# A change to a kernel

A Trainium2 kernel in raw Bass. Each change is traced through the code before it is run; then its result is given, and at the end why.

## The inputs

From the reference program:

~~~python
kernel_name = 'mk_vit_tower_d1_tok_img1024_r4_061dac'
~~~

The reference program's inputs, by name, type and shape:

~~~text
x: float32 [32, 3, 96, 96]
L0_tok_W: float32 [256, 768]
L0_tok_b: float32 [256]
L0_tok_cls_token: float32 [1, 1, 256]
L0_tok_pos_enc: float32 [1, 37, 256]
L0_attn_Wq: float32 [256, 256]
L0_attn_Wk: float32 [256, 256]
L0_attn_Wo: float32 [256, 256]
L0_attn_U_b: float32 [256, 64]
L0_attn_V_b: float32 [256, 64]
L0_attn_W_b: float32 [256, 64]
L0_attn_bias_b: float32 [256]
L0_attn_U_t: float32 [256, 64]
L0_attn_V_t: float32 [256, 64]
L0_attn_W_t: float32 [256, 64]
L0_attn_X_t: float32 [256, 64]
L0_attn_bias_t: float32 [256]
L0_attn_alpha: float32 []
L0_ffn_w_router: float32 [256, 8]
L0_ffn_b_router: float32 [8]
L0_ffn_w1: float32 [8, 256, 1024]
L0_ffn_b1: float32 [8, 1024]
L0_ffn_w2: float32 [8, 1024, 256]
L0_ffn_b2: float32 [8, 256]
~~~

## The kernel

This version passes the check below. Parts that the changes do not touch are left out, as marked.

~~~python
import concourse.bass as bass
from concourse import mybir
from contextlib import ExitStack
import numpy as np
B, CH, IMG, PATCH = 32, 3, 96, 16
NP_ = IMG // PATCH
T = NP_ * NP_ + 1
N = B * T
D = 256
KD = D // 128
R = 64
NE, F = 8, 1024
KF = F // 128
CAP = max(1, int(1.25 * N / NE))
SLOT_TILES = 2
PAIRS = KF // 2
SL = CAP + CAP % 2
ST = 96
SIZES = [min(ST, SL - s * ST) for s in range(SLOT_TILES)]
TT = 128
NT = -(-N // TT)
LAST = N - (NT - 1) * TT
KP = CH * PATCH * PATCH // 128
GROUPS = [(0, 3), (3, 3), (6, 2), (8, 2)]
HEADS = [(0, 3), (3, 3), (6, 4)]
HELD = 1
PICKS = [range(1), range(1, 6), range(6, NT)]
BRIDGES = {('slots', 2): 2}
WARM_UP = 6
CHOICES = [(0, 3), (3, 3), (6, 4)]
ENDS = [0] + [-(-(t0 + n) * TT // T) for t0, n in HEADS[:2]] + [B]
PATCHES = list(zip(ENDS[:-1], ENDS[1:]))
NP2 = T - 1
FIRST = PATCHES[0][1] * NP2
PIECES = [(0, 1), (1, 3), (3, KP)]
SPLIT = (1, 2)
INSIDE = KP // 2 - 1
WIDTHS = [min(N, (t0 + n) * TT) - t0 * TT for t0, n in HEADS]
WIDE = max(PATCHES[g][1] - PATCHES[g][0] for g in SPLIT) * NP2
EPS = 1e-5
VECS = T + 4
READ = NE + 1
HALF = D // 2
ROW = D + READ
STRIDES = {3: ROW, 2: 512}
FLOOR = -87.5
SC = NE * SLOT_TILES
PARTS = 3
ID_SUM = 2
ID_PARTS = ID_SUM + 1
EVEN_ROWS = 16
NOWHERE = 1000.0
def layout(*widths):
    ends = np.cumsum(widths)
    return [slice(int(e - w), int(e)) for w, e in zip(widths, ends)]
C_WR1, C_ID, C_WR0, C_SCALE, C_NEG, C_IOTA, C_IDS, C_TRASH, C_EPS = layout(
    READ, 128, READ, T, TT, SL + 1, ID_SUM * NT, SC, 1)
A_WQ, A_WK, A_WO, A_V, A_W, A_U, A_X = layout(KD * D, KD * D, KD * D, KD * 2 * R, KD * 2 * R,
                                              KD * (2 * R + 1), KD * 2 * R)
V_VEC, V_B1, V_B2, V_WR, V_ALPHA, V_BR = layout(KD * VECS, NE * KF, NE * KD, KD * NE, 1, NE)
def constants():
# ... lines 62 to 73 left out
    return c
def even_runs(rows):
    whole = rows // EVEN_ROWS * EVEN_ROWS
    return [(0, whole), (whole, rows)] if whole < rows else [(0, rows)]
def blocks(a):
    return a.reshape(-1, 128, a.shape[-1]).transpose(1, 0, 2).reshape(128, -1)
def vit_block(nc, first, patches, const, vectors, attn, w1, w2, b2_rows, xrows, out):
    f32r = mybir.dt.float32r
    f32, bf16, i32, u32 = mybir.dt.float32, mybir.dt.bfloat16, mybir.dt.int32, mybir.dt.uint32
    ALU, ACT, AX = mybir.AluOpType, mybir.ActivationFunctionType, mybir.AxisListType
    with ExitStack() as ctx:
        def sb(name, shape, dt=f32):
            return ctx.enter_context(nc.sbuf_tensor(name, shape, dt))
        def sem(name):
            return ctx.enter_context(nc.semaphore(name))
# ... lines 89 to 95 left out
        def wide(ap, k=KD):
            return ap.rearrange("p (k n) -> p k n", k=k)
        def grid(row, tiles, k, n, p=TT):
            return row.rearrange("p (a b n) -> p a b n", a=1, b=1).broadcast_to((p, tiles, k, n))
        def spread(per_choice, tiles, n, p=TT):
            return per_choice.rearrange("p t (k a) -> p t k a", a=1).broadcast_to((p, tiles, 2, n))
# ... lines 102 to 122 left out
        prod = sb("prod", [128, N])
        xn = sb("xn", [TT, NT, D])
        h2 = sb("h2", [TT, NT, D + 2 * READ])
        onehot = sb("onehot", [TT, NT, SL])
        rows_in = [sb(f"rows_in{q}", [ST, SLOT_TILES, D]) for q in range(2)]
        def held(i, k):
            return first_t[:, :, :].rearrange("p k d -> p (k d)")[:, i * SL:(i + k) * SL].rearrange("p (k s) -> p k s", k=k)
# ... lines 130 to 132 left out
        def in_parts(n):
            return [wide(flat_parts[:, i * KD * WIDTHS[n]:(i + 1) * KD * WIDTHS[n]]) for i in range(2)]
# ... lines 135 to 145 left out
        m_h, m_l = (sb(n, [128, 3, KD, 2 * R], f32r) for n in ("m_h", "m_l"))
        uw = sb("uw", [128, ROW])
        u_scale = sb("u_scale", [128, 1])
        bias_o = sb("bias_o", [128, KD])
# ... lines 150 to 167 left out
        which = sb("which", [TT, NT, 8], u32)
# ... lines 169 to 196 left out
        ps = ctx.enter_context(nc.psum_tensor("ps", [128, 8 * 512], f32))
        def bank(b):
            return ps[:, b * 512:(b + 1) * 512]
        UP_BANKS = (0, 1, 2, 3)
        IN_BANK = 5
        MARKS_BANK = 6
        DOWN_BANKS = (4, 7)
# ... lines 204 to 214 left out
        psum_filled = sem("psum_filled")
        dve_drained = sem("dve_drained")
        act_drained = sem("act_drained")
        dve_step = sem("dve_step")
        var_ready, std_ready = sem("var_ready"), sem("std_ready")
        squared = sem("squared")
        stats1_ready, stats2_ready = sem("stats1_ready"), sem("stats2_ready")
        rows_stored = [sem(f"rows_stored{g}") for g in range(len(GROUPS))]
        out_stored = sem("out_stored")
        added = sem("added")
# ... lines 225 to 229 left out
        w2_in = [sem(f"w2_in{q}") for q in range(2)]
        first_w1_in, first_w2_in = sem("first_w1_in"), sem("first_w2_in")
        onehot_ready, picked = sem("onehot_ready"), sem("picked")
        slots_placed, slots_found = sem("slots_placed"), sem("slots_found")
        places_known, rows_marked = sem("places_known"), sem("rows_marked")
        marks_ready, marks_looked, src_ready, dst_ready = (
            sem(n) for n in ("marks_ready", "marks_looked", "src_ready", "dst_ready"))
        gathered = [sem(f"gathered{q}") for q in range(2)]
        in_turned, buf_ready, half_ready = sem("in_turned"), sem("buf_ready"), sem("half_ready")
        up_done, hid_ready, down_done, out_t_ready = (
            sem(n) for n in ("up_done", "hid_ready", "down_done", "out_t_ready"))
        out_turned, out_s_ready = sem("out_turned"), sem("out_s_ready")
        logits_read, biases_ready = sem("logits_read"), sem("biases_ready")
        slots_known = sem("slots_known")
        w2_high, w2_split = sem("w2_high"), sem("w2_split")
        hid_high, hid_split, low_read = sem("hid_high"), sem("hid_split"), sem("low_read")
        prepared = sem("prepared")
        last_b2_in = sem("last_b2_in")
        A, B_, C, E = range(len(GROUPS))
        UNITS = [("proj", A, 0), ("mac", 0, 2), ("uw", 0, 1), ("norm1", A, 0), ("proj", B_, 3), ("uw2", 0, 1),
                 ("norm1", B_, 3), ("xn_t", A, 1), ("proj", C, 2), ("a", A, 0), ("norm1", C, 1), ("xn_t", B_, 3),
                 ("zc", A, 2), ("zc", B_, 3), ("xn_t", C, 1), ("a", B_, 2), ("z", C, 0), ("zc", C, 0), ("norm2", A, 3),
                 ("a", C, 1), ("norm2", B_, 2), ("norm2", C, 3), ("slots", 0, 0), ("norm2", E, 1), ("pick", 0, 2), ("slots", 1, 0),
                 ("pick", 1, 2), ("slots", 2, 1), ("pick", 2, 2)]
        PLACE = {(kind, n): u for u, (kind, n) in enumerate(unit[:2] for unit in UNITS if unit[0] != "pick")}
        PICK_SLOT = 2
        HALVES_BEFORE = {("z", C): A}
        DVE_ORDER = [("proj", A), ("uw", 0), ("proj", B_), ("stats1", B_), ("xn_low", A), ("rstd1", B_), ("proj", C),
                     ("stats1", C), ("xn_low", B_), ("rstd1", C), ("sums", A), ("sums", B_), ("xn_low", C), ("prod", A),
                     ("prod", B_), ("sums", C), ("prod", C), ("rstd2", A), ("choose", 0), ("place", 0), ("count", 0),
                     ("rstd2", B_), ("choose", 1), ("rstd2", C),
                     ("place", 1), ("rstd2", E), ("choose", 2), ("below", 0), ("place", 2), ("count", 1), ("count", 2)]
        ACT_ORDER = [("mac", 0), ("root1", A), ("norm1", A), ("uw2", 0), ("m_high", 0), ("xn_high", A), ("root1", B_),
                     ("norm1", B_), ("xn_high", B_), ("root1", C), ("norm1", C), ("xn_high", C), ("keep2", A),
                     ("squares2", A), ("root2", A), ("keep2", B_),
                     ("squares2", B_), ("root2", B_), ("keep2", C), ("squares2", C), ("root2", C), ("keep2", E),
                     ("squares2", E), ("root2", E), ("rows2", C), ("rows2", E), ("exp", 0)]
        POOL_ROWS = (A, B_)
        POOL_TILES = 3
        STORE_ORDER = [("keep2", A), ("keep2", B_), ("rows2", A), ("keep2", C), ("rows2", B_), ("keep2", E), ("rows2", C),
                       ("rows2", E)]
        EARLY = [("stats1", A), ("rstd1", A)]
        LAST_READ = {"proj": "proj", "uw": "uw", "uw2": "uw2", "z": "sums", "zc": "sums", "xn_t": "xn_low", "a": "prod", "slots": "count",
                     "norm2": "keep2", "mac": "mac", "norm1": "norm1"}
        def last_read(kind, n):
            return LAST_READ[kind], n
        READS = [last_read(kind, n) for kind, n, _ in UNITS if kind != "pick"]
        READS += [step for step in ACT_ORDER if step[0] == "rows2"]
        DVE_READS = [step for step in DVE_ORDER if step in READS]
        ACT_READS = [step for step in ACT_ORDER if step in READS]
        def drained(eng, kind, n):
            done(eng, last_read(kind, n))
        def done(eng, step):
            if step[0] == "rows2" and step[1] in POOL_ROWS:
                eng.wait_ge(rows_made, POOL_ROWS.index(step[1]) + 1)
            elif step in DVE_READS:
                eng.wait_ge(dve_drained, DVE_READS.index(step) + 1)
            else:
                eng.wait_ge(act_drained, ACT_READS.index(step) + 1)
        def nth(order, kinds, step):
            return [s for s in (EARLY if order is DVE_ORDER else []) + order if s[0] in kinds].index(step) + 1
        def slot(kind, n):
            s = next(unit[2] for unit in UNITS if unit[:2] == (kind, n))
            return ps[:, s * 1024:(s + 1) * 1024]
        def slots_at(n):
            at = n % 2 * 512
            return slot("slots", n)[0:TT, at:at + CHOICES[n][1] * NE]
        pick_slot = wide(ps[:, PICK_SLOT * 1024:(PICK_SLOT + 1) * 1024])[:, :, 0:SL]
        def filled(eng, kind, n):
            eng.wait_ge(psum_filled, PLACE[kind, n] + 1)
            return slots_at(n) if kind == "slots" else slot(kind, n)
        def rows_of(t):
            return TT if t < NT - 1 else LAST
        def patch_cols(g):
            a, b = PATCHES[g]
            return KP * (a * NP2 - FIRST), KP * (b * NP2 - FIRST)
        def row_start(n, i):
            return i * STRIDES[GROUPS[n][1]]
        def tile_parts(a, b):
            return [(TT, a, b)] if b < NT else [(TT, a, NT - 1), (LAST, NT - 1, NT)]
        def head_of(g):
            return min(g, C)
        def head_cols(h):
            t0, n = HEADS[h]
            return t0 * TT, min(N, (t0 + n) * TT)
        def patch_width(g):
            return (PATCHES[g][1] - PATCHES[g][0]) * NP2
        def raw_patches(g):
            return wide(patch_t[:, slice(*patch_cols(g))], KP)
        def halves(row):
            return row.rearrange("p (h d) -> p h d", h=2)
        def both_halves(row):
            return row[:, 0:2 * (HALF + READ)].rearrange("p (h d) -> p h d", h=2)[:, :, 0:HALF]
        def normal_rows(eng, g):
            t0, n = GROUPS[g]
            for t in range(t0, t0 + n):
                r = rows_of(t)
                dst, src = halves(xn[0:r, t]), both_halves(h2[0:r, t])
                mul, add = rstd[0:r, NT + t:NT + t + 1], nmr[0:r, NT + t:NT + t + 1]
                if g in POOL_ROWS:
                    ins = eng.tensor_scalar(dst, src, mul, add, ALU.mult, ALU.add)
                else:
                    ins = eng.activation(dst, src, ACT.Identity, bias=add, scale=mul)
            return ins
        block = ctx.enter_context(nc.Block())
        @block.sync
        def _(sp):
# ... lines 337 to 346 left out
            def load_w1(e, into, landed):
                sp.dma_start(into, w1[e].rearrange("(k p) f -> p k f", p=128)).then_inc(landed, 16)
            def load_w2(e, into, landed):
                sp.dma_start(into, w2[e].rearrange("(k p) d -> p k d", p=128)).then_inc(landed, 16)
# ... lines 351 to 356 left out
            for s, size in enumerate(SIZES):
                sp.dma_start(out[N + s * ST:N + s * ST + size], zeros[0:size, :]).then_inc(out_stored, 16)
            def store_rows(dram, rows, t0, n, stored):
                whole = n - (t0 + n == NT)
                for a, b in even_runs(TT):
                    sp.dma_start(dram[t0 * TT:(t0 + whole) * TT].rearrange("(t p) d -> p t d", p=TT)[a:b],
                                 rows[a:b, t0:t0 + whole]).then_inc(stored, 16)
                if whole < n:
                    for a, b in even_runs(LAST):
                        sp.dma_start(dram[N - LAST + a:N - LAST + b], rows[a:b, NT - 1]).then_inc(stored, 16)
            drained(sp, "uw", 0)
            drained(sp, "mac", 0)
# ... lines 369 to 372 left out
            for step in STORE_ORDER:
                if step[0] == "rows2":
                    done(sp, step)
                    store_rows(xrows, xn, *GROUPS[step[1]], rows_stored[step[1]])
                elif step[0] == "keep2":
                    done(sp, step)
                    for h in range(2):
                        at = h * (HALF + READ)
                        store_rows(out[:, h * HALF:(h + 1) * HALF], h2[:, :, at:at + HALF], *GROUPS[step[1]], out_stored)
            def load_behind(e, q):
                sp.wait_ge(up_done, (e - 1) * PAIRS)
                load_w1(e, w1_s[q], w1_in[q])
                sp.wait_ge(down_done, (e - 1) * KD)
                load_w2(e, w2_s[q], w2_in[q])
# ... lines 387 to 395 left out
        def _(pool):
# ... lines 397 to 401 left out
            def by_image(ap):
                return ap.rearrange("p (b t) -> p b t", t=T)
            images = by_image(same_image[:, :])
            pool.memset(images[:, :, 0:1], 0.0).then_inc(pool_set, 1)
            pool.memset(images[:, :, 1:T], 1.0).then_inc(pool_set, 1)
            pool.memset(h2[:, NT - 1, HALF:HALF + READ], 0.0).then_inc(pool_set, 1)
            pool.memset(squares[:, NT - 1:NT], 0.0).then_inc(pool_set, 1)
            pool.memset(xn[:, NT - 1], 0.0).then_inc(pool_set, 1)
            pool.memset(at_p[:, NT - 1], 0.0).then_inc(pool_set, 1)
            pool.wait_ge(const_in, 16)
            pool.tensor_copy(by_image(z_s[:, :]), scale.rearrange("p (b t) -> p b t", b=1).broadcast_to((128, B, T))
                             ).then_inc(pool_step, 1)
            def add_bias(n):
                c0, c1 = head_cols(n)
                drained(pool, "proj", n)
                for k in range(KD):
                    ins = pool.tensor_scalar(hb_t[:, k, c0:c1], h_t[:, k, c0:c1], bias_o[:, k:k + 1], None, ALU.add)
                ins.then_inc(biased, 1)
# ... lines 420 to 426 left out
            pool.wait_ge(m_split, 3)
            add_bias(B_)
            add_bias(C)
            pool.wait_ge(biased, len(HEADS))
            for n in range(len(HEADS)):
                c0, c1 = head_cols(n)
                pool.wait_ge(z_summed, nth(DVE_ORDER, ("sums",), ("sums", n)))
                pool.tensor_tensor(z_s[R:, c0:c1], z_run[R:, c0:c1], z_s[R:, c0:c1], ALU.mult).then_inc(pool_step, 1)
                pool_steps += 1
# ... lines 436 to 439 left out
            def make_rows(n):
                pool.wait_ge(stats2_ready, nth(DVE_ORDER, ("rstd2",), ("rstd2", n)))
                normal_rows(pool, n).then_inc(rows_made, 1)
            make_rows(A)
            make_rows(B_)
            pool.wait_ge(slots_placed, 1)
            for t in range(POOL_TILES):
# ... lines 447 to 449 left out
            def gather(e, q):
                if e > SLOT_TILES:
                    pool.wait_ge(in_turned, e - 2)
                for s in range(SLOT_TILES):
                    c = e * SLOT_TILES + s
                    pool.indirect_dma_start(
                        out=rows_in[q][0:SIZES[s], s, :], out_offset=None, in_=xrows[:, :],
                        in_offset=bass.IndirectOffsetOnAxis(ap=src_row[0:SIZES[s], c:c + 1], axis=0),
                    ).then_inc(gathered[q], 16)
            def add_out(e, q):
                if e == 0:
                    pool.wait_ge(out_stored, 16 * (len(SIZES) + 2 * (len(GROUPS) * len(even_runs(TT)) + len(even_runs(LAST)))))
                else:
                    pool.wait_ge(added, e * 16 * SLOT_TILES)
                pool.sem_inc(out_free, 1)
                for s in range(SLOT_TILES):
# ... lines 466 to 471 left out
                    ).then_inc(added, 16)
            for g, (t0, n) in enumerate(GROUPS):
                pool.wait_ge(rows_stored[g], 16 * (len(even_runs(TT)) + (t0 + n == NT) * len(even_runs(LAST))))
            pool.memset(spare[:, :], 0.0)
            pool.wait_ge(src_ready, 1)
            gather(1, 1)
            gather(2, 0)
            pool.wait_ge(dst_ready, 1)
            for e in range(1, NE):
                add_out(e - 1, (e - 1) % 2)
                if e + 2 < NE:
                    gather(e + 2, e % 2)
            add_out(NE - 1, (NE - 1) % 2)
        @block.scalar
        def _(act):
            def copy(dst, src):
                return act.activation(dst, src, ACT.Copy)
            def take_roots(kind, g):
                base = 0 if kind == "root1" else NT
                if kind == "root1":
                    act.wait_ge(var_ready, nth(DVE_ORDER, ("stats1",), ("stats1", g)))
                    for r, a, b in tile_parts(HEADS[g][0], sum(HEADS[g])):
                        ins = act.activation(std[0:r, a:b], mv[0:r, a:b, 1], ACT.Sqrt, bias=eps_col[0:r])
                else:
                    act.wait_ge(squared, nth(ACT_ORDER, ("squares2",), ("squares2", g)))
                    a, b = GROUPS[g][0], sum(GROUPS[g])
                    ins = act.activation(std[:, base + a:base + b], squares[:, a:b], ACT.Sqrt, bias=eps_col, scale=1.0 / D)
                ins.then_inc(std_ready, 1)
            def keep2(n):
                t0, c = GROUPS[n]
                p = filled(act, "norm2", n)
                for r, a, b in tile_parts(t0, t0 + c):
                    at = row_start(n, a - t0)
                    if b - a == 1:
                        ins = copy(h2[0:r, a, 0:ROW], p[0:r, at:at + ROW])
                    else:
                        rows = p[0:r, at:at + row_start(n, b - a)].rearrange("p (t d) -> p t d", t=b - a)
                        ins = copy(h2[0:r, a:b, 0:ROW], rows[:, :, 0:ROW])
                ins.then_inc(act_drained, 1)
            def sum_squares(g):
                done(act, ("keep2", g))
                drained(act, "xn_t", head_of(g))
                t0, n = GROUPS[g]
                for t in range(t0, t0 + n):
                    r = rows_of(t)
                    ins = act.activation(halves(xn[0:r, t]), both_halves(h2[0:r, t]), ACT.Square,
                                         bias=h2[0:r, t, HALF + NE:HALF + READ], scale=-1.0,
                                         accum_out=squares[0:r, t:t + 1])
                ins.then_inc(squared, 1)
            def norm1(g):
                p = slot("norm1", g)
                t0, n = HEADS[g]
                for i in range(n):
                    t = t0 + i
                    r = rows_of(t)
                    ins = act.activation(xn[0:r, t], p[0:r, i * D:(i + 1) * D], ACT.Identity,
                                         bias=nmr[0:r, t:t + 1], scale=rstd[0:r, t:t + 1])
                ins.then_inc(act_drained, 1)
            def rows2(g):
                act.wait_ge(stats2_ready, nth(DVE_ORDER, ("rstd2",), ("rstd2", g)))
                normal_rows(act, g).then_inc(act_drained, 1)
            act.wait_ge(pool_set, 2)
            act.activation(idle[:, :], zeros[0:1, 0:1], ACT.Sqrt)
            for i, (a, b) in enumerate(PIECES):
                act.wait_ge(first_in[i], 16)
                copy(tok_h[:, a:b], tok_wt[:, a:b]).then_inc(tok_high, 1)
            def patches_high(g, inside=None):
                act.wait_ge(patch_in[g], 16)
                for k in range(KP):
                    if g != SPLIT[0] and k < KP - 1:
                        act.wait_ge(patch_used, (SPLIT.index(g) - 1) * (KP - 1) + k + 1)
                    elif g != SPLIT[0]:
                        act.wait_ge(psum_filled, PLACE["proj", g - 1] + 1)
                    copy(patch_h[:, k, 0:patch_width(g)], raw_patches(g)[:, k]).then_inc(patch_high, 1)
                    if k == inside:
                        act.wait_ge(const_in, 16)
                        take_roots("root1", A)
            patches_high(SPLIT[0])
            for kind, n in ACT_ORDER:
                if kind == "mac":
                    p = filled(act, kind, n)
                    copy(m_a[:, :, :], p[:, 0:256].rearrange("p (k r) -> p k r", k=KD))
                    copy(m_c[:, :, :], p[:, 256:512].rearrange("p (k r) -> p k r", k=KD)).then_inc(act_drained, 1)
                    patches_high(SPLIT[1], inside=INSIDE + 1)
                elif kind in ("root1", "root2"):
                    if (kind, n) != ("root1", A):
                        take_roots(kind, n)
                elif kind == "m_high":
                    drained(act, "mac", 0)
                    for m, factor in enumerate((m_a, m_c, xt_pad)):
                        copy(m_h[:, m], factor[:, :, :]).then_inc(m_high, 1)
                elif kind == "norm1":
                    if n == C:
                        act.wait_ge(pool_set, 10)
                    act.wait_ge(stats1_ready, nth(DVE_ORDER, ("rstd1",), ("rstd1", n)))
                    norm1(n)
                elif kind == "xn_high":
                    p = filled(act, "xn_t", n).rearrange("p (k s) -> p k s", k=KD)
                    copy(xn_parts[n][0], p[:, :, 0:WIDTHS[n]]).then_inc(xn_high, 1)
                elif kind == "squares2":
                    sum_squares(n)
                elif kind == "keep2":
                    keep2(n)
                elif kind == "rows2":
                    rows2(n)
                elif kind == "uw2":
                    p = filled(act, kind, n)
                    act.wait_ge(dve_step, 1)
                    act.activation(uw[:, :], p[:, 0:ROW], ACT.Copy, scale=u_scale[:, 0:1]).then_inc(act_drained, 1)
                elif kind == "exp":
                    act.wait_ge(below_ready, 1)
                    act.activation(expd[:, :, :], below[:, :, :], ACT.Exp).then_inc(exp_ready, 1)
            act.activation(idle[:, :], eps_col[0:1], ACT.Gelu)
            act.wait_ge(picked, KD)
            copy(buf_t[0][:, 1:], pick_slot[:, 1:]).then_inc(half_ready, 1)
            act.wait_ge(places_known, 1)
            act.activation(row_marks, at_q, ACT.Copy, scale=ids[:, 0:1]).then_inc(rows_marked, 1)
            def hidden(e, q, pair):
                if pair == 0:
                    act.wait_ge(biases_ready, e + 1)
                act.wait_ge(up_done, e * PAIRS + pair + 1)
                for f in (2 * pair, 2 * pair + 1):
                    ins = act.activation(hid[:, f, :], bank(UP_BANKS[pair])[:, (f % 2) * SL:(f % 2 + 1) * SL], ACT.Gelu,
                                         bias=b1_cur[q][:, f:f + 1])
                ins.then_inc(hid_ready, 1)
            def split_w2_high(e, q):
                act.wait_ge(w2_in[q], 8 * (e + q))
                for pair in range(PAIRS):
                    f = slice(2 * pair, 2 * pair + 2)
                    copy(w2_h[q][:, f], w2_s[q][:, f]).then_inc(w2_high, 1)
            def read_low(e):
                for k in range(KD):
                    act.wait_ge(down_done, e * KD + k + 1)
                    copy(out_low[:, k], bank(DOWN_BANKS[k])[:, SL:2 * SL]).then_inc(low_read, 1)
            def weigh(e, q):
                act.wait_ge(out_turned, e + 1)
                act.wait_ge(coef_ready, e + 1)
                act.wait_ge(out_free, e + 1)
                for s, size in enumerate(SIZES):
                    ins = act.activation(out_s[q][0:size, s, :], bank(6)[0:size, s * D:(s + 1) * D], ACT.Copy,
                                         scale=coef_cur[q][0:size, s:s + 1])
                ins.then_inc(out_s_ready, 1)
# ... lines 614 to 630 left out
        def _(dve):
            steps = [0]
            def step(ins):
                steps[0] += 1
                ins.then_inc(dve_step, 1)
                dve.wait_ge(dve_step, steps[0])
            def stats1(g):
                t0, n = HEADS[g]
                p = filled(dve, "norm1", g)
                for i in range(n):
                    r = rows_of(t0 + i)
                    ins = dve.bn_stats(bn[0:r, t0 + i], p[0:r, i * D:(i + 1) * D])
                step(ins)
                for i in range(n):
                    ins = dve.bn_aggr(mv[0:rows_of(t0 + i), t0 + i], bn[0:rows_of(t0 + i), t0 + i])
                ins.then_inc(var_ready, 1)
            def spread_rows(kind, g):
                base = 0 if kind == "rstd1" else NT
                dve.wait_ge(std_ready, nth(ACT_ORDER, ("root1", "root2"), ("root1" if kind == "rstd1" else "root2", g)))
                t0, c = (HEADS if kind == "rstd1" else GROUPS)[g]
                parts = tile_parts(t0, t0 + c) if kind == "rstd1" else [(TT, t0, t0 + c)]
                for r, a, b in parts:
                    ins = dve.reciprocal(rstd[0:r, base + a:base + b], std[0:r, base + a:base + b])
                step(ins)
                if kind == "rstd2":
                    for r, a, b in parts:
                        for t in range(a, b):
                            dve.scalar_tensor_tensor(logit[0:r, t], h2[0:r, t, HALF:HALF + NE], rstd[0:r, NT + t:NT + t + 1],
                                                     b_router_s[0:r], ALU.mult, ALU.add)
                for r, a, b in parts:
                    mean = mv[0:r, a:b, 0] if kind == "rstd1" else h2[0:r, a:b, HALF + NE]
                    ins = dve.scalar_tensor_tensor(nmr[0:r, base + a:base + b], mean, -1.0,
                                                   rstd[0:r, base + a:base + b], ALU.mult, ALU.mult)
                ins.then_inc(stats1_ready if kind == "rstd1" else stats2_ready, 1)
            dve.wait_ge(vec_in, 16)
            dve.wait_ge(pool_set, 7)
# ... lines 667 to 672 left out
            def set_bias():
                dve.wait_ge(attn_in, 16)
                dve.scalar_tensor_tensor(u_cat[:, :, 2 * R], vec_t[:, :, T + 3], alpha_s, vec_t[:, :, T + 2],
                                         ALU.mult, ALU.add).then_inc(bias_ready, 1)
# ... lines 677 to 681 left out
            def patches_low(g, stats_behind=None, rest_behind=None):
                for k in range(KP):
                    dve.wait_ge(patch_high, SPLIT.index(g) * KP + k + 1)
                    w = patch_width(g)
                    dve.tensor_tensor(patch_l[:, k, 0:w], raw_patches(g)[:, k], patch_h[:, k, 0:w], ALU.subtract
                                      ).then_inc(patch_split, 1)
                    if k == stats_behind:
                        stats1(A)
                    if k == rest_behind:
                        spread_rows("rstd1", A)
            def set_prefix():
                dve.wait_ge(const_in, 16)
                dve.tensor_copy(neg_prefix[:, :], cst[0:TT, C_NEG]).then_inc(prepared, 1)
            def per_token(c, n):
                return c.rearrange("p (t a) -> p t a", a=1).broadcast_to((TT, NT, n))
            def choose(g):
                t0, n = CHOICES[g]
                tiles = range(t0, t0 + n)
                ts = slice(t0, t0 + n)
                top1 = top2[:, ts, 0:1].broadcast_to((TT, n, NE))
                dve.wait_ge(stats2_ready, max(nth(DVE_ORDER, ("rstd2",), ("rstd2", m)) for m, (first, _) in enumerate(GROUPS)
                                              if first in tiles))
                for t in tiles:
                    ins = dve.max(top2[:, t], logit[:, t])
                step(ins)
                dve.scalar_tensor_tensor(floored[:, ts], top1, FLOOR, logit[:, ts], ALU.add, ALU.max)
                step(dve.scalar_tensor_tensor(top2[:, ts, 1], top2[:, ts, 0], FLOOR, top2[:, ts, 1], ALU.add, ALU.max))
                for t in tiles:
                    ins = dve.max_index(which[:, t], top2[:, t], floored[:, t])
                step(ins)
                step(dve.tensor_tensor(is_one[:, ts], grid(iota_slot[:, 0:NE], n, 2, NE), spread(which[:, ts, 0:2], n, NE),
                                       ALU.is_equal))
                dve.tensor_tensor(chosen[:, ts], is_one[:, ts, 0], is_one[:, ts, 1], ALU.add).then_inc(chosen_ready, 1)
            def slots_of(g):
                return slots_at(g).rearrange("p (t e) -> p t e", e=NE)
            def place(g):
                t0, n = CHOICES[g]
                ts = slice(t0, t0 + n)
                filled(dve, "slots", g)
                step(dve.scalar_tensor_tensor(place0[:, ts], slots_of(g)[:, :, 0], 1.0, chosen[:, ts, 0], ALU.add, ALU.mult))
                for t in range(t0, t0 + n):
                    dve.tensor_scalar(onehot[:, t], iota_slot[:, 1:SL + 1], place0[:, t:t + 1], None, ALU.is_equal
                                      ).then_inc(onehot_ready, 1)
            def count(g):
                t0, n = CHOICES[g]
                ts = slice(t0, t0 + n)
                dve.tensor_tensor(by_expert[:, ts], is_one[:, ts],
                                  slots_of(g).rearrange("p t (a e) -> p t a e", a=1).broadcast_to((TT, n, 2, NE)),
                                  ALU.mult).then_inc(dve_drained, 1)
            def know():
                drained(dve, "slots", len(CHOICES) - 1)
                dve.tensor_reduce(slot_of[:, :], by_expert[:, :], AX.X, ALU.add).then_inc(slots_known, 1)
            def running_sums(n):
                c0, c1 = head_cols(n)
                p = filled(dve, "z" if n == C else "zc", n)
                w = c1 - c0
                before, same = (0.0, 0.0), same_image[:, c0:c1]
                if n:
                    before = (z_run[R:, c0 - 1:c0], c_run[:, c0 - 1:c0])
                    dve.wait_ge(z_summed, nth(DVE_ORDER, ("sums",), ("sums", n - 1)))
                    drained(dve, "zc", n - 1)
                dve.tensor_tensor_scan(z_run[R:, c0:c1], same[R:], p[R:, 0:w], before[0], ALU.mult, ALU.add
                                       ).then_inc(z_summed, 1)
                filled(dve, "zc", n)
                dve.tensor_tensor_scan(c_run[:, c0:c1], same, p[:, 512:512 + w], before[1], ALU.mult, ALU.add
                                       ).then_inc(dve_drained, 1)
            def multiply(n):
                c0, c1 = head_cols(n)
                dve.wait_ge(scaled, n + 1)
                dve.tensor_tensor(prod[:, c0:c1], filled(dve, "a", n)[:, 0:c1 - c0], prod[:, c0:c1], ALU.mult
                                  ).then_inc(dve_drained, 1)
            dve.tensor_copy(b1_cur[0][:, :], b1_t[:, 0:KF])
            dve.tensor_copy(b2_cur[0][:, :], b2_t[:, 0:KD]).then_inc(biases_ready, 1)
            for kind, n in DVE_ORDER:
                if kind == "uw":
                    patches_low(SPLIT[0])
                    p = filled(dve, kind, n)
                    both = wide(p[:, 0:512])
                    dve.tensor_copy(uw_t, both[:, :, 0:2 * R])
                    dve.wait_ge(const_in, 16)
                    for k in range(KD):
                        dve.tensor_tensor(wr_c[k][:, 0:NE], wr_s[:, k], p[:, 512:512 + NE], ALU.subtract)
                    dve.tensor_copy(bias_o[:, :], both[:, :, 2 * R]).then_inc(dve_drained, 1)
                    patches_low(SPLIT[1], stats_behind=INSIDE - 1, rest_behind=INSIDE + 1)
                    set_prefix()
                elif kind == "proj":
                    p = filled(dve, kind, n)
                    b0, b1_ = PATCHES[n]
                    nb = b1_ - b0
                    for k in range(KD):
                        dst = h_t[:, k, b0 * T:b1_ * T].rearrange("p (b t) -> p b t", t=T)[:, :, 1:T]
                        src = p[:, k * 512:k * 512 + nb * NP2].rearrange("p (b t) -> p b t", t=NP2)
                        ins = dve.tensor_tensor(dst, src, table[:, k:k + 1, 1:T].broadcast_to((128, nb, NP2)), ALU.add)
                    ins.then_inc(dve_drained, 1)
                elif kind == "stats1":
                    stats1(n)
                elif kind in ("rstd1", "rstd2"):
                    spread_rows(kind, n)
                elif kind == "xn_low":
                    p = filled(dve, "xn_t", n).rearrange("p (k s) -> p k s", k=KD)[:, :, 0:WIDTHS[n]]
                    dve.wait_ge(xn_high, n + 1)
                    high, low = xn_parts[n]
                    dve.tensor_tensor(low, p, high, ALU.subtract).then_inc(dve_drained, 1)
                elif kind == "sums":
                    running_sums(n)
                elif kind == "prod":
                    multiply(n)
                elif kind == "choose":
                    choose(n)
                elif kind == "place":
                    place(n)
                elif kind == "count":
                    count(n)
                elif kind == "below":
                    dve.tensor_tensor(below[:, :, 0:NE], logit[:, :, :], per_token(top2[:, :, 0], NE), ALU.subtract)
                    dve.tensor_tensor(below[:, :, NE:], top2[:, :, 0:2], per_token(top2[:, :, 0], 2), ALU.subtract
                                      ).then_inc(below_ready, 1)
            def marked(ins):
                steps[0] += 1
                ins.then_inc(dve_step, 1)
                return steps[0]
            def behind(n):
                dve.wait_ge(dve_step, n)
            def find_slots(a, b):
                for r, i, j in tile_parts(a, b):
                    if i < j:
                        dve.tensor_tensor(at_p[0:r, i:j], grid(iota_slot[0:r, 0:ST], j - i, 2, ST, r),
                                          spread(slot_p[0:r, i:j], j - i, ST, r), ALU.is_equal)
            def part_of(c):
                return marked(dve.tensor_copy(parts[:, :, :, c], weight[:, :, :]))
            def rest_after(c):
                return marked(dve.tensor_tensor(weight[:, :, :], weight[:, :, :], parts[:, :, :, c], ALU.subtract))
            def read_marks():
                dve.wait_ge(marks_looked, 1)
                taken = bank(MARKS_BANK)[0:ST, 0:SC]
                part = [bank(MARKS_BANK)[0:ST, (ID_PARTS + c) * SC:(ID_PARTS + c + 1) * SC] for c in range(PARTS)]
                with nc.allow_low_precision(reason="two whole numbers that sum to a row's number"):
                    dve.tensor_reduce(src_row[:, :], bank(MARKS_BANK)[0:ST, SC:ID_PARTS * SC].rearrange("p (c q) -> p q c", c=ID_SUM),
                                      AX.X, ALU.add).then_inc(src_ready, 1)
# ... lines 821 to 827 left out
            def take_in(e, q, first=False):
                if first:
                    dve.wait_ge(picked, 1)
                    src = pick_slot
                else:
                    dve.wait_ge(in_turned, e)
                    src = wide(bank(IN_BANK)[:, 0:KD * SL])
                half = slice(0, 1 if first else KD)
                dve.tensor_copy(buf_t[q][:, half], src[:, half]).then_inc(buf_ready, 1)
                if not first:
                    load_biases(e, q)
            def load_biases(e, q):
                dve.tensor_copy(b1_cur[q][:, :], b1_t[:, bass.ds(e * KF, KF)])
                dve.tensor_copy(b2_cur[q][:, :], b2_t[:, bass.ds(e * KD, KD)]).then_inc(biases_ready, 1)
            def split_hidden(e):
                for pair in range(PAIRS):
                    f = slice(2 * pair, 2 * pair + 2)
                    dve.wait_ge(hid_ready, e * PAIRS + pair + 1)
                    dve.tensor_copy(hid_hl[:, f, 0], hid[:, f]).then_inc(hid_high, 1)
                    dve.wait_ge(hid_high, (e - 1) * PAIRS + pair + 1)
                    dve.tensor_tensor(hid_hl[:, f, 1], hid[:, f], hid_hl[:, f, 0], ALU.subtract).then_inc(hid_split, 1)
            def split_w2_low(e, q, pairs):
                for pair in pairs:
                    f = slice(2 * pair, 2 * pair + 2)
                    dve.wait_ge(w2_high, (e - 1) * PAIRS + pair + 1)
                    dve.tensor_tensor(w2_l[q][:, f], w2_s[q][:, f], w2_h[q][:, f], ALU.subtract).then_inc(w2_split, 1)
            def read_both(e, q):
                for k in range(KD):
                    dve.wait_ge(low_read, (e - 1) * KD + k + 1)
                    ins = dve.scalar_tensor_tensor(out_t[:, k, :], bank(DOWN_BANKS[k])[:, 0:SL], b2_cur[q][:, k:k + 1],
                                                   out_low[:, k], ALU.add, ALU.add)
                ins.then_inc(out_t_ready, 1)
            def read_out(e, q):
                for k in range(KD):
                    dve.wait_ge(down_done, e * KD + k + 1)
                    ins = dve.tensor_scalar(out_t[:, k, :], bank(DOWN_BANKS[k])[:, 0:SL], b2_cur[q][:, k:k + 1],
                                            None, ALU.add)
                ins.then_inc(out_t_ready, 1)
# ... lines 866 to 933 left out
            def last_coef(s, size):
                c = (NE - 1) * SLOT_TILES + s
                return coef[0:size, c:c + 1]
# ... lines 937 to 947 left out
        def _(pe):
            def look_up(dst):
                pe.wait_ge(marks_ready, 1)
                pe.wait_ge(slots_found, 2 * POOL_TILES)
                pe.wait_ge(rows_marked, 1)
                pe.wait_ge(pool_set, 11)
                for t in range(NT):
                    for k in range(2):
                        ins = pe.matmul(dst, at_p[:, t, k, :], marks[:, t, k].rearrange("p c q -> p (c q)"),
                                        start=t + k == 0, stop=t == NT - 1 and k == 1)
                ins.then_inc(marks_looked, 1)
            def pick(g):
                if g < len(PICKS) - 1:
                    pick_tiles(PICKS[g], range(KD))
                    return
                for k in range(KD):
                    pick_tiles(PICKS[g], [k]).then_inc(picked, 1)
            def pick_tiles(tiles, halves):
                for t in tiles:
                    for m, (first, _n) in enumerate(GROUPS):
                        if t == first:
                            done(pe, ("rows2", m))
                    pe.wait_ge(onehot_ready, t + 1)
                    for k in halves:
                        ins = pe.matmul(pick_slot[:, k, :], xn[:, t, k * 128:(k + 1) * 128], onehot[:, t, :],
                                        start=t == 0, stop=t == NT - 1)
                return ins
            def factor_product(dst, n, m):
                high, low = xn_parts[n]
                for i, (w, x) in enumerate(((m_h, high), (m_l, high), (m_h, low))):
                    for k in range(KD):
                        ins = pe.matmul(dst[:, 0:WIDTHS[n]], w[:, m, k, :], x[:, k, :], start=i + k == 0, stop=i == 2 and k == KD - 1)
                return ins
            def claim(u):
                before = [v for v in range(u) if UNITS[v][2] == UNITS[u][2] and UNITS[v][0] not in ("slots", "pick", "z")]
                if before:
                    drained(pe, *UNITS[before[-1]][:2])
            pe.wait_ge(pool_set, 1)
            for _ in range(WARM_UP):
                pe.matmul(slot("uw", 0)[:, 0:128], mean_mat[:, :], mean_mat[:, :], start=True, stop=True)
            def bridge(products, spare):
                for _ in range(products):
                    pe.matmul(spare, mean_mat[:, :], mean_mat[:, :], start=True, stop=True)
            def rows_turned(n):
                p = slot("norm1", n)
                pe.wait_ge(const_in, 16)
                pe.wait_ge(dve_step, 2)
                drained(pe, "proj", n)
                t0, c = HEADS[n]
                for i in range(c):
                    r = rows_of(t0 + i)
                    cols = slice((t0 + i) * TT, (t0 + i) * TT + r)
                    for k in range(KD):
                        ins = pe.transpose(p[0:r, i * D + k * 128:i * D + (k + 1) * 128], h_t[:, k, cols], ident)
                return ins
            def into_row(p, n, i, a, b, left, right, first=False, last=False):
                r = rows_of(GROUPS[n][0] + i)
                edge = (row_start(n, i) + a) // 512 * 512 + 512 - row_start(n, i)
                for x, y in ((a, min(b, edge)), (edge, b)):
                    if x < y:
                        fresh = first and (row_start(n, i) + x) % 512 == 0
                        ins = pe.matmul(p[0:r, row_start(n, i) + x:row_start(n, i) + y], left, right[:, x - a:y - a],
                                        start=fresh, stop=last, skip_group_check=True)
                return ins
            def tiles_of(n):
                t0, c = GROUPS[n]
                return [(i, slice((t0 + i) * TT, (t0 + i) * TT + rows_of(t0 + i))) for i in range(c)]
            def residual_rows(n):
                p = slot("norm2", n)
                pe.wait_ge(biased, head_of(n) + 1)
                drained(pe, "uw", 0)
                for i, cols in tiles_of(n):
                    into_row(p, n, i, 0, HALF + READ, hb_t[:, 0, cols], mixed[0], first=True)
                    into_row(p, n, i, HALF, ROW, hb_t[:, 1, cols], mixed[1], first=True)
            def products_added(n):
                p = slot("norm2", n)
                drained(pe, "uw2", 0)
                done(pe, ("prod", head_of(n)))
                for i, cols in tiles_of(n):
                    ins = into_row(p, n, i, 0, ROW, prod[:, cols], uw, last=True)
                return ins
            def turned_back(n):
                p = slot("xn_t", n)
                drained(pe, "norm1", n)
                t0, c = HEADS[n]
                if n == C:
                    pe.wait_ge(pool_set, 10)
                for i in range(c):
                    for k in range(KD):
                        ins = pe.transpose(p[:, k * 512 + i * TT:k * 512 + (i + 1) * TT],
                                           xn[:, t0 + i, k * 128:(k + 1) * 128], ident)
                return ins
            for u, (kind, n, _slot) in enumerate(UNITS):
                if (kind, n) in (("norm1", A), ("norm1", B_), ("xn_t", A)):
                    continue
                if (kind, n) in HALVES_BEFORE:
                    claim(PLACE["norm2", HALVES_BEFORE[kind, n]])
                    residual_rows(HALVES_BEFORE[kind, n])
                claim(u)
# ... lines 1047 to 1071 left out
                elif kind == "proj":
                    nb = PATCHES[n][1] - PATCHES[n][0]
                    if n in SPLIT:
                        pe.wait_ge(tok_split, len(PIECES))
                        products = [(tok_h, patch_h), (tok_l, patch_h), (tok_h, patch_l)]
                        for k in range(KP):
# ... lines 1078 to 1087 left out
                            if (n, k) == (C, INSIDE):
                                claim(PLACE["norm1", B_])
                                rows_turned(B_).then_inc(psum_filled, 1)
                                claim(PLACE["xn_t", A])
                                turned_back(A).then_inc(psum_filled, 1)
# ... lines 1093 to 1134 left out
            def turn_in(e, q):
                pe.wait_ge(gathered[q], 16 * (e + q))
                for k in range(KD):
                    for s, size in enumerate(SIZES):
                        ins = pe.transpose(bank(IN_BANK)[:, k * SL + s * ST:k * SL + s * ST + size],
                                           rows_in[q][0:size, s, k * 128:(k + 1) * 128], ident[0:size, 0:size])
                ins.then_inc(in_turned, 1)
            def up(e, q, pair, reused):
                if pair == 0:
                    pe.wait_ge(w1_in[q] if reused else first_w1_in, 8 * (e + q) if reused else 16)
                    pe.wait_ge(buf_ready, e + 1)
                weights = w1_s[q] if reused else w1_first
                if reused:
                    pe.wait_ge(hid_ready, (e - 1) * PAIRS + pair + 1)
                for f in (2 * pair, 2 * pair + 1):
                    for k in range(KD):
                        ins = pe.matmul(bank(UP_BANKS[pair])[:, (f % 2) * SL:(f % 2 + 1) * SL], weights[:, k, f * 128:(f + 1) * 128],
                                        buf_t[q][:, k, :], start=k == 0, stop=k == KD - 1)
                ins.then_inc(up_done, 1)
            def up_first():
                pe.wait_ge(first_w1_in, 16)
                for k, f in ((0, 0), (0, 2), (1, 0), (1, 2), (0, 1), (1, 1), (0, 3), (1, 3)):
                    if (k, f) == (0, 0):
                        pe.wait_ge(buf_ready, 1)
                    if (k, f) == (1, 0):
                        pe.wait_ge(half_ready, 1)
                    ins = pe.matmul(bank(UP_BANKS[f // 2])[:, (f % 2) * SL:(f % 2 + 1) * SL], w1_first[:, k, f * 128:(f + 1) * 128],
                                    buf_t[0][:, k, :], start=k == 0, stop=k == KD - 1)
                    if k == KD - 1 and f % 2:
                        ins.then_inc(up_done, 1)
            def down(e, q, d, blocks):
                for f in blocks:
                    if d == 0 and f % 2 == 0:
                        pe.wait_ge(hid_ready, e * PAIRS + f // 2 + 1)
                    ins = pe.matmul(bank(DOWN_BANKS[d])[:, 0:SL], w2_first[:, f, d * 128:(d + 1) * 128], hid[:, f, :],
                                    start=f == 0, stop=f == KF - 1)
                if blocks[-1] == KF - 1:
                    ins.then_inc(down_done, 1)
# ... lines 1173 to 1185 left out
            def turn_out(e):
                pe.wait_ge(out_t_ready, e + 1)
                for s, size in enumerate(SIZES):
                    for k in range(KD):
                        ins = pe.transpose(bank(6)[0:size, s * D + k * 128:s * D + (k + 1) * 128],
                                           out_t[:, k, s * ST:s * ST + size], ident)
                ins.then_inc(out_turned, 1)
# ... lines 1193 to 1239 left out
def kernel(x, L0_tok_W, L0_tok_b, L0_tok_cls_token, L0_tok_pos_enc, L0_attn_Wq, L0_attn_Wk, L0_attn_Wo,
# ... lines 1241 to 1244 left out
    from concourse.bass_utils import run_bass_kernel_spmd
    def rows(*parts):
        return np.concatenate([np.asarray(p).reshape(-1, D) for p in parts])
    def wide(*parts):
        return np.concatenate([np.asarray(p) for p in parts], 1)
# ... lines 1250 to 1267 left out
    args = [nc.dram_tensor(name, a.shape, f32, kind="ExternalInput").ap() for name, a in arrays.items()]
    args.append(nc.dram_tensor("xrows", (N, D), f32).ap())
    args.append(nc.dram_tensor("out_rows", (N + SL, D), f32, kind="ExternalOutput").ap())
# ... lines 1271 to 1274 left out
~~~

## The check

Each version is built for the chip and then run in the instruction-level simulator with its race detector on. The run must end, and the outputs must be finite and agree with the reference within bounds. A version can fail by a data race, a semaphore race, a deadlock, NaN or inf, wrong values, a read of memory that it has not written, or a refusal by the build. The simulator fills memory that was never written with NaN and refuses most reads of bytes that still belong to an earlier tile.

## Change 1, to the kernel above

~~~diff
--- before.py
+++ after.py
@@ -257,14 +257,15 @@
         DVE_ORDER = [("proj", A), ("uw", 0), ("proj", B_), ("stats1", B_), ("xn_low", A), ("rstd1", B_), ("proj", C),
                      ("stats1", C), ("xn_low", B_), ("rstd1", C), ("sums", A), ("sums", B_), ("xn_low", C), ("prod", A),
                      ("prod", B_), ("sums", C), ("prod", C), ("rstd2", A), ("choose", 0), ("place", 0), ("count", 0),
-                     ("rstd2", B_), ("choose", 1), ("rstd2", C),
+                     ("rstd2", B_), ("means", C), ("choose", 1), ("rstd2", C), ("means", E),
                      ("place", 1), ("rstd2", E), ("choose", 2), ("below", 0), ("place", 2), ("count", 1), ("count", 2)]
         ACT_ORDER = [("mac", 0), ("root1", A), ("norm1", A), ("uw2", 0), ("m_high", 0), ("xn_high", A), ("root1", B_),
                      ("norm1", B_), ("xn_high", B_), ("root1", C), ("norm1", C), ("xn_high", C), ("keep2", A),
                      ("squares2", A), ("root2", A), ("keep2", B_),
-                     ("squares2", B_), ("root2", B_), ("keep2", C), ("squares2", C), ("root2", C), ("keep2", E),
-                     ("squares2", E), ("root2", E), ("rows2", C), ("rows2", E), ("exp", 0)]
+                     ("squares2", B_), ("root2", B_), ("squares2", C), ("root2", C),
+                     ("squares2", E), ("root2", E), ("keep2", C), ("keep2", E), ("rows2", C), ("rows2", E), ("exp", 0)]
         POOL_ROWS = (A, B_)
+        LATE = (C, E)
         POOL_TILES = 3
         STORE_ORDER = [("keep2", A), ("keep2", B_), ("rows2", A), ("keep2", C), ("rows2", B_), ("keep2", E), ("rows2", C),
                        ("rows2", E)]
@@ -274,7 +275,7 @@
         def last_read(kind, n):
             return LAST_READ[kind], n
         READS = [last_read(kind, n) for kind, n, _ in UNITS if kind != "pick"]
-        READS += [step for step in ACT_ORDER if step[0] == "rows2"]
+        READS += [step for step in ACT_ORDER if step[0] == "rows2"] + [step for step in DVE_ORDER if step[0] == "means"]
         DVE_READS = [step for step in DVE_ORDER if step in READS]
         ACT_READS = [step for step in ACT_ORDER if step in READS]
         def drained(eng, kind, n):
@@ -500,21 +501,27 @@
             def keep2(n):
                 t0, c = GROUPS[n]
                 p = filled(act, "norm2", n)
-                for r, a, b in tile_parts(t0, t0 + c):
-                    at = row_start(n, a - t0)
-                    if b - a == 1:
-                        ins = copy(h2[0:r, a, 0:ROW], p[0:r, at:at + ROW])
-                    else:
-                        rows = p[0:r, at:at + row_start(n, b - a)].rearrange("p (t d) -> p t d", t=b - a)
+                if n in LATE:
+                    for r, a, b in tile_parts(t0, t0 + c):
+                        for t in range(a, b):
+                            ins = copy(both_halves(h2[0:r, t]), both_halves(p[0:r, row_start(n, t - t0):]))
+                else:
+                    for r, a, b in tile_parts(t0, t0 + c):
+                        rows = p[0:r, row_start(n, a - t0):row_start(n, b - t0)].rearrange("p (t d) -> p t d", t=b - a)
                         ins = copy(h2[0:r, a:b, 0:ROW], rows[:, :, 0:ROW])
                 ins.then_inc(act_drained, 1)
             def sum_squares(g):
-                done(act, ("keep2", g))
+                if g in LATE:
+                    filled(act, "norm2", g)
+                    done(act, ("means", g))
+                else:
+                    done(act, ("keep2", g))
                 drained(act, "xn_t", head_of(g))
                 t0, n = GROUPS[g]
                 for t in range(t0, t0 + n):
                     r = rows_of(t)
-                    ins = act.activation(halves(xn[0:r, t]), both_halves(h2[0:r, t]), ACT.Square,
+                    row = slot("norm2", g)[0:r, row_start(g, t - t0):] if g in LATE else h2[0:r, t]
+                    ins = act.activation(halves(xn[0:r, t]), both_halves(row), ACT.Square,
                                          bias=h2[0:r, t, HALF + NE:HALF + READ], scale=-1.0,
                                          accum_out=squares[0:r, t:t + 1])
                 ins.then_inc(squared, 1)
@@ -731,6 +738,13 @@
             def know():
                 drained(dve, "slots", len(CHOICES) - 1)
                 dve.tensor_reduce(slot_of[:, :], by_expert[:, :], AX.X, ALU.add).then_inc(slots_known, 1)
+            def means(n):
+                t0, c = GROUPS[n]
+                p = filled(dve, "norm2", n)
+                for r, a, b in tile_parts(t0, t0 + c):
+                    rows = p[0:r, row_start(n, a - t0):row_start(n, b - t0)].rearrange("p (t d) -> p t d", t=b - a)
+                    ins = dve.tensor_copy(h2[0:r, a:b, HALF:HALF + READ], rows[:, :, HALF:HALF + READ])
+                ins.then_inc(dve_drained, 1)
             def running_sums(n):
                 c0, c1 = head_cols(n)
                 p = filled(dve, "z" if n == C else "zc", n)
@@ -782,6 +796,8 @@
                     dve.wait_ge(xn_high, n + 1)
                     high, low = xn_parts[n]
                     dve.tensor_tensor(low, p, high, ALU.subtract).then_inc(dve_drained, 1)
+                elif kind == "means":
+                    means(n)
                 elif kind == "sums":
                     running_sums(n)
                 elif kind == "prod":
~~~

### Trace

1. The diff, hunk by hunk.
- DVE_ORDER gains ("means", C) after ("rstd2", B_) and ("means", E) after ("rstd2", C). ACT_ORDER moves keep2 C and keep2 E behind root2 E. New `LATE = (C, E)`.
- READS gains the "means" steps, which shifts the counts on `dve_drained`.
- `keep2` for C and E copies per tile only `both_halves` from the norm2 PSUM slot into `h2`. `sum_squares` for C and E waits on `filled` and ("means", g) and reads the row from PSUM.
- New `means(n)` on VectorE: copies columns HALF:HALF+READ of each row from PSUM to `h2`, increments `dve_drained`.
- The DVE loop dispatches "means".

2. Shapes. N = 1184, NT = 10, LAST = 32, HALF = 128, READ = 9, ROW = 265. GROUPS C = tiles 6,7 and E = tiles 8,9, both with stride 512. norm2 C is slot 3 (banks 6, 7), norm2 E is slot 1 (banks 2, 3). In `means(C)`: one part (128, 6, 8), `p[0:128, 0:1024]` as 2 rows of 512. In `means(E)`: parts (128, 8, 9) with p[0:512] and (32, 9, 10) with p[512:1024]. All lie inside the 1024-wide slot. `both_halves(p[0:r, 512:])` takes 274 columns of 512 and keeps 0:128 and 137:265, which the products wrote (0:ROW). For A and B the only part is 3 tiles of 265, p[0:795], the same access as before. VectorE and ScalarE read PSUM in fp32, one PSUM input each, which is legal.

3. Are the drain counts consistent? DVE_READS becomes proj A, uw, proj B, xn_low A, proj C, xn_low B, sums A, sums B, xn_low C, prod A, prod B, sums C, prod C, count 0, means C (15), means E (16), count 1 (17), count 2 (18). Each step increments `dve_drained` once in that order. ACT_READS ends keep2 A (6), keep2 B (7), keep2 C (8), keep2 E (9), rows2 C (10), rows2 E (11), unchanged in relative order. The printed waits use the index, so they follow the shift.

4. Is there a cycle? PLACE without picks: norm2 C is 21, slots 0 is 22, norm2 E 23, slots 1 24, slots 2 25. means C needs `psum_filled >= 22`; PE's claim for norm2 C waits on keep2 A (slot 3), early. ACT: squares2 C waits means C (DVE, after rstd2 B, which needs root2 B, before it on ACT). rstd2 C needs root2 C. means E needs `psum_filled >= 24`; norm2 E claims slot 1 from ("a", C), drained by prod C, and follows slots 0, which needs choose 0. rstd2 E needs root2 E, which needs means E, earlier on DVE. slots 2 claims slot 1 from norm2 E, so it waits `act_drained >= 9` (keep2 E), which now follows root2 E and needs nothing from slots 2. No cycle among the printed lines.

5. PSUM banks, two engines at once? The Trainium skill, "PSUM — Partial Sum Buffer", states that two engines on one bank and quadrant collide, reads against reads included. VectorE reads banks 6, 7 in means C; ScalarE reads them only after `done(act, ("means", g))`, value 15, which the last copy of `means` raises. For E the same with value 16. `spread_rows` reads SBUF only. keep2 C and E come after squares2 on ScalarE. PE's next write to slot 1 waits for keep2 E. The wait for bank 6 and 7 reuse by the marks and experts sits in lines left out. The printed accesses to these banks are ordered.

6. Who writes `h2[..., HALF:HALF+READ]` before its readers? Now VectorE. ScalarE reads the bias column after the means wait. `spread_rows("rstd2", C)` reads h2 columns 128:137 after `std_ready`, which follows squares2 C, which follows means C. For tile 9, `pool.memset(h2[:, NT - 1, HALF:HALF + READ], 0.0)` writes the same bytes as means E. Counting back from `pool_set, 10` guarding the `xn[:, NT - 1]` memset and 11 guarding `at_p`, the h2 memset is number 8, while VectorE's own wait is `pool_set, 7`. The order comes through a chain: xn_low C waits `filled("xn_t", C)`, and `turned_back` has `pe.wait_ge(pool_set, 10)` for C. That precedes means E on VectorE, so this overlap is closed.

7. Who writes the halves `h2[.., 0:128]` and `[137:265]` before they are read? keep2 C and E write them, now after root2 E. Readers:
- The sync queue: `done(sp, ("keep2", n))`, values 8 and 9, raised by the last copy. Closed.
- `rows2(g)` on ScalarE: `normal_rows` reads `both_halves(h2[0:r, t])`. Its only wait is `act.wait_ge(stats2_ready, nth(... ("rstd2", g)))`, 3 for C and 4 for E.

8. Does `stats2_ready` still imply keep2? Before the change the chain was keep2 g, `done(act, ("keep2", g))` in `sum_squares`, `squared`, `std_ready`, rstd2 g, `stats2_ready`. ScalarE itself waited on `act_drained` for its own copies. In the new `sum_squares` the LATE branch replaces that wait with the means wait. rstd2 C and rstd2 E depend on root2 C and root2 E, which are issued before keep2 C and E. So `stats2_ready >= 4` carries no information on either keep2.

9. ScalarE stream by hand from root2 E: copy tile 6, copy tile 7 (`act_drained` to 8), wait `psum_filled >= 24` (long met), copy tile 8, copy tile 9 (to 9), wait `stats2_ready >= 3`, activation reading h2 tile 6, tile 7 (to 10), wait `stats2_ready >= 4`, activation reading h2 tile 8, tile 9. No `wait_ge(act_drained, 8)` or 9 stands on ScalarE between the copies and these reads. Could VectorE carry it? Its rstd2 E waits only for `std_ready` from root2 E; its wait on slots 2, which does imply keep2 E, is in place 2, after both rstd2 steps, and ScalarE does not wait on that. The Trainium skill, "VectorE: DVE Perf Modes", states that the compiler treats a same-engine read-after-write as needing a semaphore and that queue order alone left stale reads on trn2. The kernel's earlier self-wait in `sum_squares` was the edge that covered these bytes. The write of h2 tile 6 by keep2 C and its read in rows2 C have no semaphore between them; tiles 7, 8, 9 likewise.

10. Remaining places. `rows2` writes `xn` tiles 6 to 9 over the Square output; `squared` leads to rstd2 and so to `stats2_ready`, which orders that pair. No new buffers are allocated. With the right order, values match the earlier version, since the PSUM row holds what `h2` held.

11. Weighing. No deadlock, no illegal operand and no bank collision appear in the printed lines. The missing edge from keep2 C to rows2 C on `h2` exists on every schedule, because it is absent from the program, and tile 6 is the first place it is met. The forecast is that the race detector reports this ScalarE write and read of `h2` as unordered. A pass would need the intervening copies to count as ordering.

Verdict before the run: it fails with a data race (chance of passing: 12 in 100).

### Result

The version failed with a data race.

~~~text
RaceCondition: Single-core race (core 0)
READ(h2) without proper synchronization with prior op WRITE(h2) which is Activation instruction #56, but this READ is only synchronized with Activation instructions through #54.
Prior Instruction I-440 : ACT Activation wait:S[psum_filled]>=22 out=[dt.float32@h2_set+1644:[[2740, 128], [137, 2], [1, 128]]] in=[dt.float32@ps_set+3072:[[4096, 128], [137, 2], [1, 128]], 0, 1, 0] func=ActivationFunctionType.Copy 
Current Instruction I-446 : ACT Activation wait:S[stats2_ready]>=3 out=[dt.float32@xn_set+1536:[[2560, 128], [1, 256]]] in=[dt.float32@h2_set+1644:[[2740, 128], [137, 2], [1, 128]], dt.float32@nmr_set+16:[[20, 128], [1, 1]], dt.float32@rstd_set+16:[[20, 128], [1, 1]], 0] func=ActivationFunctionType.Identity 
~~~

## Trying a fix

Step 9 of the trace found this fault: I-440, Activation #56, is the tile 6 copy of `keep2(C)`, and I-446 is its reader in `rows2(C)`, synchronized only through #54. `rows2` has to wait for `keep2` of its own group, which mends C and E.

~~~diff
--- before.py
+++ after.py
@@ -537,4 +537,5 @@
             def rows2(g):
                 act.wait_ge(stats2_ready, nth(DVE_ORDER, ("rstd2",), ("rstd2", g)))
+                done(act, ("keep2", g))
                 normal_rows(act, g).then_inc(act_drained, 1)
             act.wait_ge(pool_set, 2)
~~~

`done` resolves to `act_drained` 8 for C and 9 for E, raised by the last copy of each `keep2`, both issued earlier on ScalarE, so no cycle arises. The increment to 9 follows the one to 8 on the same queue. The counts stay unchanged. What remains is a fault hidden behind this stop, likely only in a left-out reader of these banks or a left-out literal count on `dve_drained`; a pass is expected. Chance of passing: 90 in 100.

The patched version passed the check.

The run confirms that the one added wait is enough for the check, for C and E together; the patched version was not run on a chip. The patch cures the fault: each `rows2` waits for the last copy of its own `keep2` and for nothing later. It keeps the whole change. The hidden fault that the forecast allowed for did not show.

## Why change 1 failed

A read on the same engine needs a wait or an explicit drain that covers the write; the checker's message applies this rule to the pair. In the passing kernel `done(act, ("keep2", g))` in `sum_squares` protected these reads.

On a chip the harm is unsettled: the Trainium skill, "VectorE: DVE Perf Modes", measured stale same-engine reads for consecutive instructions, while here three copies lie between; not run.

The trace in hindsight. Steps 8 and 9 decided it, and they hold.

Step 5 left the reuse of banks 6 and 7 to left-out lines, and step 6 counted back to `pool_set` number 8. The patched version passed with only the added wait, so the check found no fault at either place; the pass does not prove the number itself. The doubt in step 11 is settled: intervening copies do not count as ordering for the checker.

To carry over. When a step on one engine is moved later or a self-wait is dropped from one branch, list every later reader of the bytes it writes, same-engine readers included, and check that a wait at or before each reader on its engine still derives from an increment by that write or by a later compute instruction on the writing engine, unless an explicit drain orders the pair.
